# A change to a kernel

A Trainium2 kernel in Tile for eight cores. Each change is traced through the code before it is run; then its result is given, and at the end why.

## The inputs

From the reference program:

~~~python
kernel_name = 'mk_perceiver_d1_seqx_r4_5e67eb'
~~~

The reference program's inputs, by name, type and shape, before any split over the cores:

~~~text
x: bfloat16 [1, 128, 256]
ctx_1024: bfloat16 [1, 12544, 256]
L0_xattn_Wq: bfloat16 [256, 1024]
L0_xattn_Wk: bfloat16 [256, 1024]
L0_xattn_Wv: bfloat16 [256, 1024]
L0_xattn_Wo: bfloat16 [1024, 256]
L0_attn_W_qkv: bfloat16 [768, 256]
L0_attn_proj: bfloat16 [16, 16, 128]
L0_attn_W_out: bfloat16 [256, 256]
L0_attn_b_out: bfloat16 [256]
L0_ffn_gate_w: bfloat16 [16, 256]
L0_ffn_w1: bfloat16 [16, 256, 1024]
L0_ffn_w2: bfloat16 [16, 1024, 256]
~~~

## The kernel

This version passes the check below. Parts that the changes do not touch are left out, as marked.

~~~python
import concourse.bass as bass
from concourse import mybir
BF = mybir.dt.bfloat16
F32 = mybir.dt.float32
ALU = mybir.AluOpType
ACT = mybir.ActivationFunctionType
ENG = mybir.EngineType
MESH = ("core_a", "core_b", "hbm")
GROUPS = [list(range(8))]
NT = 12
E1 = 65
SAFE = (70.0 / 0.125) ** 2
def input_shard_spec():
    return {
        "L0_attn_proj": (MESH, None, None),
        "L0_ffn_w1": (MESH, None, None),
        "L0_ffn_w2": (MESH, None, None),
    }
def kernel(tc, ins, outs):
    nc = tc.nc
    x_d = ins["x"]
    ctx_d = ins["ctx_1024"]
    out_d = outs[0]
    pid = nc.partition_id()
    with tc.sbuf_pool(name="const", bufs=1) as cp, tc.sbuf_pool(name="work", bufs=1) as wp:
        x_sb = cp.tile([128, 256], BF, name="x_sb")
        nc.sync.dma_start(out=x_sb[:], in_=x_d[0])
        ctx_sb = cp.tile([128, NT + 1, 256], BF, name="ctx_sb")
        wq_sb = cp.tile([128, 2, 2, 64], BF, name="wq_sb")
        wk_sb = cp.tile([128, 2, 1024], BF, name="wk_sb")
        wv_sb = cp.tile([128, 2, 1024], BF, name="wv_sb")
        wq_src = ins["L0_xattn_Wq"].rearrange("(c p) (h n) -> p h c n", p=128, h=2)
        wk_src = ins["L0_xattn_Wk"].rearrange("(c p) n -> p c n", p=128)
        wv_src = ins["L0_xattn_Wv"].rearrange("(c p) n -> p c n", p=128)
        def load_ctx(t, n, row):
            nc.sync.dma_start(out=ctx_sb[:, t:t + n, :],
                              in_=ctx_d[0, bass.ds(row, 128 * n), :].rearrange("(t p) d -> p t d", p=128))
        nc.sync.dma_start(out=wk_sb[:, :, 0:512], in_=wk_src[:, :, 0:512])
        for h in range(2):
            nc.sync.dma_start(out=wq_sb[:, h], in_=wq_src[:, h, :, bass.ds(pid * 64, 64)])
        load_ctx(0, 4, pid * 1536)
        nc.sync.dma_start(out=wk_sb[:, :, 512:1024], in_=wk_src[:, :, 512:1024])
        nc.sync.dma_start(out=wv_sb[:, :, 0:512], in_=wv_src[:, :, 0:512])
        load_ctx(4, 4, pid * 1536 + 512)
        load_ctx(8, 4, pid * 1536 + 1024)
        load_ctx(12, 1, (pid // 4) * 128 + 12288)
        nc.sync.dma_start(out=wv_sb[:, :, 512:1024], in_=wv_src[:, :, 512:1024])
        quad = pid % 4
        eps = cp.tile([128, 1], F32, name="eps")
        nc.vector.memset(eps[:], 1e-5)
        lneps = cp.tile([128, 1], F32, name="lneps")
        nc.vector.memset(lneps[:], -18.420680743952367)
        warm = cp.tile([128, 512], BF, name="warm")
        nc.vector.memset(warm[:], 0.0)
        nc.scalar.preload_act_table_set("natural_log_exp_and_others")
        ones = cp.tile([128, 128], BF, name="ones")
        nc.vector.memset(ones[:], 1.0)
        n2 = cp.tile([128, NT + 1], F32, name="n2")
        sc = cp.tile([128, NT + 1], F32, name="sc")
        qn_all = cp.tile([128, 8, 1], F32, name="qn_all")
        fl_all = cp.tile([128, 8, 1], F32, name="fl_all")
        flag = cp.tile([1, 1], mybir.dt.int32, name="flag")
        ident = cp.tile([128, 128], BF, name="ident")
# ... lines 64 to 66 left out
        v_sb = cp.tile([128, NT, 2, 8, E1], BF, name="v_sb")
        nc.vector.memset(v_sb[:, :, :, :, 64:65], 1.0)
        kT = cp.tile([128, 2, 4, NT * 128], BF, name="kT")
        q_x = cp.tile([128, 2, 256], BF, name="q_x")
        wkx = cp.tile([128, 2, 2, 128], BF, name="wkx")
        wvx = cp.tile([128, 2, 2, 128], BF, name="wvx")
        vx_sb = cp.tile([128, 4, E1], BF, name="vx_sb")
        nc.vector.memset(vx_sb[:, :, 64:65], 1.0)
        xfull = cp.tile([128, 2, 8, E1], BF, name="xfull")
        wqk16 = cp.tile([16, 4, 256], BF, name="wqk16")
        wvg = cp.tile([48, 256], BF, name="wvg")
        proj_sb = cp.tile([16, 2, 128], BF, name="proj_sb")
        wout_sb = cp.tile([128, 2, 256], BF, name="wout_sb")
        bout_sb = cp.tile([1, 256], BF, name="bout_sb")
        boutT = cp.tile([128, 2, 1], BF, name="boutT")
        wo_sb = cp.tile([128, 8, 256], BF, name="wo_sb")
        w1_sb = cp.tile([128, 2, 2, 1024], BF, name="w1_sb")
        w2_sb = cp.tile([128, 2, 8, 256], BF, name="w2_sb")
        tri = cp.tile([128, 128], BF, name="tri")
        iota_e = cp.tile([128, 16], mybir.dt.uint32, name="iota_e")
        eoff = cp.tile([1, 16], BF, name="eoff")
        ones_row = cp.tile([1, 128], BF, name="ones_row")
        slot = cp.tile([128, 16, 32], F32, name="slot")
        slotT = cp.tile([64, 8], F32, name="slotT")
        slot_own = cp.tile([128, 2, 10], F32, name="slot_own")
        v1 = cp.tile([128, 2, 17], BF, name="v1")
        eo = cp.tile([64, 256], BF, name="eo")
        eo_all = cp.tile([64, 8, 256], BF, name="eo_all")
        def own_cols(w, i, n):
            return w[:].rearrange("p c (h f) -> p c h f", h=2)[:, :, :, bass.ds(i * n, n)]
        def late_loads(after):
            nc.gpsimd.tensor_copy(out=wqk16[0:1, 0, 0:1], in_=after)
            wqkv = ins["L0_attn_W_qkv"]
            for s in range(2):
                nc.sync.dma_start(out=wqk16[:, 2 * s:2 * s + 2, :],
                                  in_=wqkv[bass.ds(pid * 32 + 256 * s, 32), :].rearrange("(h j) d -> j h d", j=16))
            nc.sync.dma_start(out=wvg[0:32, :], in_=wqkv[bass.ds(pid * 32 + 512, 32), :])
            nc.sync.dma_start(out=wvg[32:48, :], in_=ins["L0_ffn_gate_w"][:, :])
            nc.sync.dma_start(out=proj_sb[:], in_=ins["L0_attn_proj"].rearrange("h j f -> j h f"))
            nc.sync.dma_start(out=wout_sb[:], in_=ins["L0_attn_W_out"].rearrange("(c p) i -> p c i", p=128))
            nc.sync.dma_start(out=bout_sb[:], in_=ins["L0_attn_b_out"][:].unsqueeze(0))
            nc.sync.dma_start(out=boutT[:], in_=ins["L0_attn_b_out"][:].rearrange("(c p one) -> p c one", p=128, one=1))
            for h in range(2):
                nc.sync.dma_start(out=wo_sb[64 * h:64 * h + 64], in_=ins["L0_xattn_Wo"][512 * h:512 * h + 512, :].rearrange("(r p) n -> p r n", p=64))
            for e in range(2):
                nc.sync.dma_start(out=w1_sb[:, e], in_=ins["L0_ffn_w1"][e].rearrange("(c p) f -> p c f", p=128))
                nc.sync.dma_start(out=w2_sb[:, e], in_=ins["L0_ffn_w2"][e].rearrange("(c p) d -> p c d", p=128))
            nc.gpsimd.memset(xfull[:], 0.0)
            nc.gpsimd.tensor_copy(out=wkx[:], in_=own_cols(wk_sb, quad, 128))
            nc.gpsimd.tensor_copy(out=wvx[:], in_=own_cols(wv_sb, quad, 128))
            nc.gpsimd.memset(q_x[:], 0.0)
            for h in range(2):
                for g in range(2):
                    nc.gpsimd.tensor_copy(out=q_x[64 * g:64 * g + 64, h, 128 * g:128 * g + 128],
                                          in_=q_all[h][64 * g:64 * g + 64, bass.ds(quad * 2 + g, 1), :].rearrange("p r l -> p (r l)"))
        def late_constants():
            nc.gpsimd.memset(tri[:], 1.0)
            nc.gpsimd.affine_select(out=tri[:], in_=tri[:], pattern=[[1, 128]], compare_op=ALU.is_ge,
                                    fill=0.0, base=0, channel_multiplier=-1)
            nc.gpsimd.iota(iota_e[:], pattern=[[1, 16]], base=0, channel_multiplier=0)
            nc.gpsimd.iota(eoff[:], pattern=[[128, 16]], base=0, channel_multiplier=0, allow_small_or_imprecise_dtypes=True)
            nc.gpsimd.memset(ones_row[:], 1.0)
            nc.gpsimd.memset(slot[:], -1.0)
            nc.gpsimd.iota(slot[:, :, 0:10], pattern=[[128, 16], [1, 10]], base=1, channel_multiplier=0,
                           allow_small_or_imprecise_dtypes=True)
            nc.gpsimd.tensor_copy(out=slot_own[:], in_=slot[:, bass.ds(pid * 2, 2), 0:10])
            nc.gpsimd.memset(eo_all[:], 0.0)
            nc.gpsimd.memset(slotT[:], -1.0)
            for e in range(2):
                nc.gpsimd.iota(slotT[32 * e:32 * e + 10, :], pattern=[[256, 8]], base=128 * e + 1, channel_multiplier=1,
                               allow_small_or_imprecise_dtypes=True)
        def rstd_of(src, name, st=None):
            if st is None:
                st = wp.tile([128, 6], F32, name=name + "_st", tag=name + "_st")
                nc.vector.bn_stats(out=st[:], in_=src)
            mv = wp.tile([128, 2], F32, name=name + "_mv", tag=name + "_mv")
            nc.vector.bn_aggr(out=mv[:], in_=st[:])
            lnv = wp.tile([128, 1], F32, name=name + "_ln", tag=name + "_ln")
            nc.scalar.activation(out=lnv[:], in_=mv[:, 1:2], func=ACT.Ln, bias=eps[:])
            rstd = wp.tile([128, 1], F32, name=name + "_rs", tag=name + "_rs")
            nc.scalar.activation(out=rstd[:], in_=lnv[:], func=ACT.Exp, scale=-0.5)
            return mv, rstd, lnv
        ctxT = cp.tile([128, 2, (NT + 1) * 128], BF, name="ctxT")
        q_all = [cp.tile([128, 8, 128], BF, name=f"q_all{h}") for h in range(2)]
        wall = cp.tile([128, 2, 544], BF, name="wall")
        gateT = cp.tile([128, 2, 16], BF, name="gateT")
        woutT = cp.tile([128, 2, 256], BF, name="woutT")
        wgT = cp.tile([128, 2, 16], BF, name="wgT")
        bg = cp.tile([1, 16], BF, name="bg")
        recv = [wp.tile([128, 8, E1], BF, name=f"recv{h}") for h in range(2)]
        part = [wp.tile([128, 8, E1], BF, name=f"part{h}") for h in range(2)]
        o_sb = wp.tile([128, 2, 64], BF, name="o_sb")
        oT = wp.tile([128, 128], BF, name="oT")
        oT_all = wp.tile([128, 8, 128], BF, name="oT_all")
        def exchange(dst, src, **kw):
            with tc.collective(replica_groups=GROUPS, shared_outs=[dst], sems=1) as cc:
                inc = cc.remote_dma_broadcast_einops(dst, src, remote_sem=cc.sems[0], **kw)
                cc.wait_inc(cc.sems[0], inc, acquire=[dst])
        with tc.psum_pool(name="pa", bufs=1) as pa, tc.manual_schedule(engines={ENG.PE, ENG.DVE, ENG.Activation, ENG.Pool, ENG.SP}):
            with tc.psum_pool(name="ps", bufs=1) as ps:
                def dummy(n):
                    wps = pa.tile([128, 512], F32, name="wps", tag="u", bufs=2)
                    for _ in range(n):
                        nc.tensor.matmul(wps[:], lhsT=warm[:, 0:128], rhs=warm[:], start=True, stop=True)
                def ctx_transpose(t0, n, act=False, tag="u"):
                    ct_ps = pa.tile([128, 2, 512], BF, name="ct_ps", tag=tag, bufs=2 if tag == "u" else 1)
                    for j in range(n):
                        for c in range(2):
                            nc.tensor.transpose(ct_ps[:, c, 128 * j:128 * j + 128], ctx_sb[:, t0 + j, 128 * c:128 * c + 128], ident[:])
                    if act:
                        nc.scalar.copy(out=ctxT[:, :, 128 * t0:128 * (t0 + n)], in_=ct_ps[:, :, 0:128 * n])
                    else:
                        nc.vector.tensor_copy(out=ctxT[:, :, 128 * t0:128 * (t0 + n)], in_=ct_ps[:, :, 0:128 * n])
                def evacuate(dst, src, act):
                    if act:
                        nc.scalar.copy(out=dst, in_=src)
                    else:
                        nc.vector.tensor_copy(out=dst, in_=src)
                def k_cols(i, h):
                    return lambda c: wk_sb[:, c, 512 * h + 128 * i:512 * h + 128 * i + 128]
                def k_pair(i, h, g, act):
                    k_ps = ps.tile([128, 2, 512], F32, name="kk_ps", tag="S", bufs=2)
                    for j in range(2):
                        for c in range(2):
                            nc.tensor.matmul(k_ps[:, j, :], lhsT=k_cols(i + j, h)(c), rhs=ctxT[:, c, 512 * g:512 * g + 512],
                                             start=c == 0, stop=c == 1)
                    evacuate(kT[:, h, i:i + 2, 512 * g:512 * g + 512], k_ps[:], act)
                def k_unit(i, h, g, act):
                    k_ps = pa.tile([128, 512], F32, name="k_ps", tag="u", bufs=2)
                    for c in range(2):
                        nc.tensor.matmul(k_ps[:], lhsT=k_cols(i, h)(c), rhs=ctxT[:, c, 512 * g:512 * g + 512], start=c == 0, stop=c == 1)
                    evacuate(kT[:, h, i, 512 * g:512 * g + 512], k_ps[:], act)
                def v_unit(t, h, act):
                    v_ps = pa.tile([128, 512], F32, name="v_ps", tag="u", bufs=2)
                    for c in range(2):
                        nc.tensor.matmul(v_ps[:], lhsT=ctxT[:, c, 128 * t:128 * t + 128], rhs=wv_sb[:, c, 512 * h:512 * h + 512],
                                         start=c == 0, stop=c == 1)
                    evacuate(v_sb[:, t, h, :, 0:64], v_ps[:].rearrange("p (r d) -> p r d", r=8), act)
                k_units = [(i, h, g) for h in range(2) for g in range(NT // 4) for i in range(4)][4:]
                v_units = [(t, h) for h in range(2) for t in range(NT)]
                def next_k(act=False):
                    if k_units:
                        k_unit(*k_units.pop(0), act)
                def next_v(act=False):
                    if v_units:
                        v_unit(*v_units.pop(0), act)
                def norms(t0, t1):
                    for t in range(t0, t1):
                        nsq = wp.tile([128, 256], BF, name="nsq", tag="nsq", bufs=2)
                        nc.scalar.activation(out=nsq[:], in_=ctx_sb[:, t, :], func=ACT.Square, accum_out=n2[:, t:t + 1])
                ok = wp.tile([128, NT + 1], F32, name="ok")
                qm2 = wp.tile([128, 1], F32, name="qm2")
                def scales(t0, t1):
                    nc.vector.tensor_scalar(out=ok[:, t0:t1], in0=n2[:, t0:t1], scalar1=qm2[:], scalar2=SAFE, op0=ALU.mult, op1=ALU.is_lt)
                    nc.vector.tensor_scalar(out=sc[:, t0:t1], in0=ok[:, t0:t1], scalar1=0.125, scalar2=None, op0=ALU.mult)
                mv, rstd, _ = rstd_of(x_sb[:], "ln1")
                xn = wp.tile([128, 256], BF, name="xn")
                nc.vector.tensor_scalar(out=xn[:], in0=x_sb[:], scalar1=mv[:, 0:1], scalar2=rstd[:], op0=ALU.subtract, op1=ALU.mult)
                wqd = wp.tile([128, 2, 2, 2, 64], BF, name="wqd")
                nc.gpsimd.tensor_copy(out=wqd[:], in_=wq_sb[:].unsqueeze(3).to_broadcast([128, 2, 2, 2, 64]))
                dummy(5)
                tp = pa.tile([128, 2, 128], BF, name="tp", tag="acc0")
                for c in range(2):
                    nc.tensor.transpose(tp[:, c, :], xn[:, 128 * c:128 * c + 128], ident[:])
                xnT = wp.tile([128, 2, 128], BF, name="xnT")
                nc.vector.tensor_copy(out=xnT[:], in_=tp[:])
                ctx_transpose(0, 2, True)
                q_ps = pa.tile([128, 2, 128], F32, name="q_ps", tag="acc0")
                for h in range(2):
                    for c in range(2):
                        nc.tensor.matmul(q_ps[:, h, :], lhsT=wqd[:, h, c].rearrange("p two d -> p (two d)"),
                                         rhs=xnT[:, c, :], start=c == 0, stop=c == 1)
                q_own = wp.tile([128, 2, 128], BF, name="q_own")
                nc.vector.tensor_copy(out=q_own[:], in_=q_ps[:])
                ctx_transpose(2, 2)
                wko = wp.tile([128, 2, 128], BF, name="wko")
                nc.vector.tensor_copy(out=wko[:].rearrange("p c (h d) -> p c h d", h=2), in_=own_cols(wk_sb, pid, 64))
                wkt_ps = pa.tile([128, 2, 128], BF, name="wkt_ps", tag="acc1")
                for c in range(2):
                    nc.tensor.transpose(wkt_ps[:, c, :], wko[:, c, :], ident[:])
                wkT = wp.tile([128, 2, 128], BF, name="wkT")
                nc.vector.tensor_copy(out=wkT[:], in_=wkt_ps[:])
                k_pair(0, 0, 0, True)
                qt_own = wp.tile([128, 2, 2, 128], BF, name="qt_own")
                for h in range(2):
                    qt_ps = pa.tile([128, 2, 128], F32, name="qt_ps", tag=f"acc{h}")
                    for c in range(2):
                        nc.tensor.matmul(qt_ps[:, c, :], lhsT=wkT[64 * h:64 * h + 64, c, :],
                                         rhs=q_own[64 * h:64 * h + 64, h, :], start=True, stop=True)
                    nc.vector.tensor_copy(out=qt_own[:, h], in_=qt_ps[:])
                sq = wp.tile([128, 2, 2, 128], BF, name="sq")
                nc.vector.tensor_tensor(out=sq[:], in0=qt_own[:], in1=qt_own[:], op=ALU.mult)
                norms(0, 2)
                k_pair(2, 0, 0, True)
                qn_ps = pa.tile([128, 2, 128], F32, name="qn_ps", tag="acc0")
                for c in range(2):
                    nc.tensor.matmul(qn_ps[:], lhsT=ones[:], rhs=sq[:, :, c, :], start=c == 0, stop=c == 1)
                qn = wp.tile([128, 1], F32, name="qn")
                nc.vector.tensor_reduce(out=qn[:], in_=qn_ps[:].rearrange("p h l -> p (h l)"), axis=mybir.AxisListType.X, op=ALU.max)
                with tc.collective(replica_groups=GROUPS, shared_outs=[q_all[0][:], q_all[1][:], qn_all[:]], sems=3) as cc:
                    incs = [cc.remote_dma_broadcast_einops(q_all[h][:], q_own[:, h, :], remote_sem=cc.sems[h], repeat="R p f -> S p R f")
                            for h in range(2)]
                    incs.append(cc.remote_dma_broadcast_einops(qn_all[:], qn[:], remote_sem=cc.sems[2], repeat="R p f -> S p R f"))
# ... lines 270 to 273 left out
                next_v(False)
                next_v(True)
                next_v(False)
                ctx_transpose(4, 4, tag="acc1")
                nc.vector.tensor_reduce(out=qm2[:], in_=qn_all[:].rearrange("p r f -> p (r f)"), axis=mybir.AxisListType.X, op=ALU.max)
                scales(0, 2)
                wqc = wp.tile([16, 4, 256], BF, name="wqc")
                wvc = wp.tile([48, 256], BF, name="wvc")
                sm = wp.tile([48, 6], F32, name="sm")
                wc = wp.tile([48, 6], F32, name="wc")
                def prep0():
                    nc.vector.tensor_reduce(out=sm[:, 4:5], in_=wvg[:], axis=mybir.AxisListType.X, op=ALU.add)
                    for i in range(4):
                        nc.vector.tensor_reduce(out=sm[0:16, i:i + 1], in_=wqk16[:, i, :], axis=mybir.AxisListType.X, op=ALU.add)
                    nc.vector.tensor_scalar(out=wc[0:16, 0:4], in0=sm[0:16, 0:4], scalar1=1.0 / 256, scalar2=None, op0=ALU.mult)
                    nc.vector.tensor_scalar(out=wc[:, 4:5], in0=sm[:, 4:5], scalar1=1.0 / 256, scalar2=None, op0=ALU.mult)
                    for i in range(4):
                        nc.gpsimd.tensor_scalar(out=wqc[:, i, :], in0=wqk16[:, i, :], scalar1=wc[0:16, i:i + 1], scalar2=None, op0=ALU.subtract)
                    nc.gpsimd.tensor_scalar(out=wvc[:], in0=wvg[:], scalar1=wc[:, 4:5], scalar2=None, op0=ALU.subtract)
                def av(acc, t, h, p_sb):
                    for r in range(8):
                        o = 512 * (r % 2) + 128 * (r // 2)
                        nc.tensor.matmul(acc[r // 4][:, (r % 4) * E1:(r % 4 + 1) * E1], lhsT=p_sb[:, o:o + 128],
                                         rhs=v_sb[:, t, h, r, :], start=(t == 0 and r % 4 == 0), stop=(t == NT - 1),
                                         skip_group_check=True)
                def score(t, h, split=False):
                    p_sb = wp.tile([128, 1024], BF, name="p_sb", tag="p_sb", bufs=5)
                    s_ps = ps.tile([128, 2, 512], F32, name="s_ps", tag="S", bufs=2)
# ... lines 302 to 312 left out
                def extra_kv():
                    vx_ps = pa.tile([128, 256], F32, name="vx_ps", tag="u", bufs=2)
# ... lines 315 to 318 left out
                    kx_ps = pa.tile([128, 2, 128], F32, name="kx_ps", tag="u", bufs=2)
# ... lines 320 to 322 left out
                    kx = wp.tile([128, 2, 128], BF, name="kx")
                    nc.vector.tensor_copy(out=kx[:], in_=kx_ps[:])
                    return kx
                def extra_scores(kx):
                    sx_ps = pa.tile([128, 2, 2, 128], F32, name="sx_ps", tag="u", bufs=2)
                    for h in range(2):
                        nc.tensor.matmul(sx_ps[:, h], lhsT=kx[:, h, :], rhs=q_x[:, h, :], start=True, stop=True)
                    px = wp.tile([128, 2, 2, 128], BF, name="px")
                    nc.scalar.activation(out=px[:].rearrange("p h r l -> p (h r l)"), in_=sx_ps[:].rearrange("p h r l -> p (h r l)"), func=ACT.Exp,
                                         scale=sc[:, NT:NT + 1])
                    return px
                def extra_av(px):
                    ax_ps = pa.tile([128, 2, 2, E1], F32, name="ax_ps", tag="u", bufs=2)
                    for h in range(2):
                        for r in range(2):
                            nc.tensor.matmul(ax_ps[:, h, r, :], lhsT=px[:, h, r, :], rhs=vx_sb[:, 2 * h + r, :], start=True, stop=True)
                    nc.vector.tensor_copy(out=xfull[:, :, bass.ds(quad * 2, 2), :], in_=ax_ps[:])
                def normalise(h, o):
                    rden = wp.tile([128, 1], F32, name="rden", tag="rden", bufs=2)
                    nc.vector.reciprocal(out=rden[:], in_=o[:, 64:65])
                    nc.vector.tensor_scalar(out=o_sb[:, h, :], in0=o[:, 0:64], scalar1=rden[:], scalar2=None, op0=ALU.mult)
                def merge(h):
                    o_ps = pa.tile([128, E1], F32, name="o_ps", tag="u", bufs=2)
                    for r in range(8):
                        nc.tensor.matmul(o_ps[:], lhsT=ident[:], rhs=recv[h][:, r, :], start=r == 0, stop=r == 7)
                    normalise(h, o_ps[:])
                def safety_flag():
                    okr = wp.tile([128, 1], BF, name="okr")
                    nc.vector.tensor_reduce(out=okr[:], in_=fl_all[:].rearrange("p r f -> p (r f)"), axis=mybir.AxisListType.X, op=ALU.min)
                    fl_ps = pa.tile([1, 1], F32, name="fl_ps", tag="u", bufs=2)
                    nc.tensor.matmul(fl_ps[:], lhsT=okr[:], rhs=ones[:, 0:1], start=True, stop=True)
                    nc.vector.tensor_scalar(out=flag[:], in0=fl_ps[:], scalar1=127.5, scalar2=None, op0=ALU.is_lt)
                def head_out(h):
                    w = slice(64 * h, 64 * h + 64)
                    ot_ps = pa.tile([128, 128], BF, name="ot_ps", tag="u", bufs=2)
                    if h == 0:
                        nc.tensor.transpose(ot_ps[0:64, :], o_sb[:, 0, :], ident[:])
                    else:
                        nc.tensor.transpose(ot_ps[:], o_sb[:].rearrange("p h d -> p (h d)"), ident[:])
                    nc.vector.tensor_copy(out=oT[w, :], in_=ot_ps[w, :])
                    exchange(oT_all[w], oT[w, :], repeat="R p f -> S p R f")
                def flush(h, acc):
                    for b in range(2):
                        dst = part[h][:, 4 * b:4 * b + 4, :]
                        src = acc[b][:].rearrange("p (r e) -> p r e", r=4)
                        if h == 0:
                            nc.vector.tensor_tensor(out=dst, in0=src, in1=xfull[:, 0, 4 * b:4 * b + 4, :], op=ALU.add)
                        elif b == 0:
                            nc.vector.tensor_copy(out=dst, in_=src)
                        else:
                            nc.scalar.copy(out=dst, in_=src)
                    exchange(recv[h][:], part[h][:], rearrange="R p S f -> S p R f")
                accs = [[pa.tile([128, 4 * E1], F32, name=f"acc{b}", tag=f"acc{b}") for b in range(2)], None]
                pend = []
                for i in range(NT):
                    h, t = divmod(2 * i, NT)
                    p_sb = [score(t, h), score(t + 1, h, i == NT - 1)]
                    if i == NT // 2 + 1:
                        accs[1] = [pa.tile([128, 4 * E1], F32, name=f"accb{b}", tag="acc%d" % b) for b in range(2)]
                    if i == NT - 1:
                        for b in range(2):
                            nc.tensor.matmul(accs[1][b][:], lhsT=ident[:], rhs=xfull[:, 1, 4 * b:4 * b + 4, :].rearrange("p r e -> p (r e)"),
                                             start=False, stop=False, skip_group_check=True)
                    if i == 0:
                        norms(2, 4)
                        ctx_transpose(8, 4, tag="acc1")
                        ctx_transpose(12, 1, tag="acc0")
                        scales(2, 4)
                    units = "k" * (2 if i < 10 else 0) + "v" * ([2, 2, 1, 1, 1][i] if i < 5 else 2)
                    units = {"kkv": "kvk", "kkvv": "kvkv"}.get(units, units)
                    n = 0
                    for u in units[:2]:
                        next_k(n == 1) if u == "k" else next_v(n == 1)
# ... lines 396 to 413 left out
                    if i == 3:
                        okm = wp.tile([128, 1], F32, name="okm")
# ... lines 416 to 429 left out
            with tc.psum_pool(name="pt", bufs=1) as pt:
                d_ps = pt.tile([128, 512], F32, name="d_ps")
                warming = [True]
                def dummy(n, w=512):
                    for _ in range(n if warming[0] else 0):
                        nc.tensor.matmul(d_ps[:, 0:w], lhsT=warm[:, 0:128], rhs=warm[:, 0:w], start=True, stop=True)
                def project():
                    for r in range(8):
                        y_mm(oT_all[:, r, :], wo_sb[:, r, :], stop=r == 7)
                y_ps = pa.tile([128, 256], F32, name="y_ps", tag="acc1")
                def y_mm(lhsT, rhs, start=False, stop=False):
                    nc.tensor.matmul(y_ps[:], lhsT=lhsT, rhs=rhs, start=start, stop=stop, skip_group_check=True)
                def prep1(s):
                    wf_ps = pt.tile([128, 2, 2, 128], F32, name="wf_ps", tag="kq"[s])
                    for c in range(2):
                        for h in range(2):
                            nc.tensor.matmul(wf_ps[:, c, h, :], lhsT=wqc[:, 2 * s + h, 128 * c:128 * c + 128],
                                             rhs=proj_sb[:, h, :], start=True, stop=True)
                    o = 288 if s == 0 else 0
                    nc.scalar.copy(out=wall[:, :, o:o + 256], in_=wf_ps[:].rearrange("p c h f -> p c (h f)"))
                def prep2():
                    wt_ps = pt.tile([128, 2, 512], BF, name="wt_ps", tag="lg")
                    for c in range(2):
                        nc.tensor.transpose(wt_ps[:, c, 0:48], wvc[:, 128 * c:128 * c + 128], ident[0:48, 0:48])
                        for k in range(2):
                            nc.tensor.transpose(wt_ps[:, c, 128 + 128 * k:256 + 128 * k], wout_sb[:, k, 128 * c:128 * c + 128], ident[:])
                    nc.scalar.copy(out=wall[:, :, 256:288], in_=wt_ps[:, :, 0:32])
                    nc.scalar.copy(out=gateT[:], in_=wt_ps[:, :, 32:48])
                    nc.scalar.copy(out=woutT[:], in_=wt_ps[:, :, 128:384])
                def prep3():
                    wg_ps = pt.tile([128, 3, 16], F32, name="wg_ps", tag="k")
                    for ci in range(2):
                        for co in range(2):
                            nc.tensor.matmul(wg_ps[:, ci, :], lhsT=wout_sb[:, co, 128 * ci:128 * ci + 128], rhs=gateT[:, co, :],
                                             start=co == 0, stop=co == 1)
                    for co in range(2):
                        nc.tensor.matmul(wg_ps[0:1, 2, :], lhsT=boutT[:, co, :], rhs=gateT[:, co, :], start=co == 0, stop=co == 1)
                    nc.scalar.copy(out=wgT[:], in_=wg_ps[:, 0:2, :])
                    nc.scalar.copy(out=bg[:], in_=wg_ps[0:1, 2, :])
                def finish_layers():
                    xb = wp.tile([128, 256], BF, name="xb", tag="xb")
                    nc.vector.tensor_copy(out=xb[:], in_=y_ps[:])
                    t1_ps = pa.tile([128, 2, 128], BF, name="t1_ps", tag="acc0")
# ... lines 473 to 476 left out
                    ez = wp.tile([128, 1], F32, name="ez", tag="ez")
                    nc.scalar.activation(out=ez[:], in_=lnv1[:], func=ACT.Exp, scale=0.5, bias=lneps[:])
                    xbT = wp.tile([128, 2, 128], BF, name="xbT", tag="xbT")
                    nc.vector.tensor_copy(out=xbT[:], in_=t1_ps[:])
                    hb = wp.tile([128, 1], F32, name="hb", tag="hb")
                    nc.vector.tensor_scalar(out=hb[:], in0=lnv1[:], scalar1=0.5, scalar2=None, op0=ALU.mult)
                    q_ps = pt.tile([128, 256], F32, name="q_ps", tag="q")
                    for c in range(2):
                        nc.tensor.matmul(q_ps[:], lhsT=xbT[:, c, :], rhs=wall[:, c, 288:544], start=c == 0, stop=c == 1)
                    k_ps = pt.tile([128, 288], F32, name="k_ps", tag="k")
                    for c in range(2):
                        nc.tensor.matmul(k_ps[:], lhsT=xbT[:, c, :], rhs=wall[:, c, 0:288], start=c == 0, stop=c == 1)
                    lg_ps = pt.tile([128, 16], F32, name="lg_ps", tag="lg")
# ... lines 490 to 494 left out
                    km = wp.tile([128, 256], F32, name="km", tag="km")
                    qm = wp.tile([128, 256], F32, name="qm", tag="qm")
                    ke = wp.tile([128, 256], F32, name="ke", tag="ke")
                    qe = wp.tile([128, 256], F32, name="qe", tag="qe")
                    kp = wp.tile([128, 256], BF, name="kp", tag="kp")
                    qp = wp.tile([128, 256], BF, name="qp", tag="qp")
# ... lines 501 to 509 left out
                    qpt_ps = pa.tile([128, 2, 128], BF, name="qpt_ps", tag="u", bufs=2)
                    for h in range(2):
                        nc.tensor.transpose(qpt_ps[:, h, :], qp[:, 128 * h:128 * h + 128], ident[:])
                    kv_ps = pa.tile([128, 2, 17], F32, name="kv_ps", tag="acc0")
# ... lines 514 to 516 left out
                    qpT = wp.tile([128, 2, 128], BF, name="qpT", tag="qpT")
                    nc.vector.tensor_copy(out=qpT[:], in_=qpt_ps[:])
                    kv = wp.tile([128, 2, 17], BF, name="kv", tag="kv")
                    nc.scalar.copy(out=kv[:], in_=kv_ps[:])
                    a_ps = pa.tile([128, 2, 17], F32, name="a_ps", tag="u", bufs=2)
# ... lines 522 to 524 left out
                    z = wp.tile([128, 2], F32, name="z", tag="z")
                    nc.vector.tensor_scalar(out=z[:], in0=a_ps[:, :, 16], scalar1=ez[:], scalar2=None, op0=ALU.add)
                    rz = wp.tile([128, 2], F32, name="rz", tag="rz")
                    nc.vector.reciprocal(out=rz[:], in_=z[:])
                    a_sb = wp.tile([128, 2, 16], BF, name="a_sb", tag="a_sb")
                    nc.vector.tensor_tensor(out=a_sb[:], in0=a_ps[:, :, 0:16], in1=rz[:].unsqueeze(2).to_broadcast([128, 2, 16]), op=ALU.mult)
                    a_all = wp.tile([128, 8, 32], BF, name="a_all", tag="a_all")
                    exchange(a_all[:], a_sb[:].rearrange("p h d -> p (h d)"), repeat="R p f -> S p R f")
                    at_ps = pa.tile([128, 2, 128], BF, name="at_ps", tag="acc0")
# ... lines 534 to 536 left out
                    aT = wp.tile([128, 2, 128], BF, name="aT", tag="aT")
# ... lines 538 to 542 left out
                    mx8 = wp.tile([128, 8], F32, name="mx8", tag="mx8")
                    ix8 = wp.tile([128, 8], mybir.dt.uint32, name="ix8", tag="ix8")
                    nc.vector.max(out=mx8[:], in_=lg_ps[:])
                    nc.vector.max_index(out=ix8[:], in_max=mx8[:], in_values=lg_ps[:])
                    lg = wp.tile([128, 16], F32, name="lg", tag="lg")
                    nc.scalar.copy(out=lg[:], in_=lg_ps[:])
                    st3 = wp.tile([128, 6], F32, name="st3", tag="st3")
                    nc.vector.bn_stats(out=st3[:], in_=y_ps[:])
                    mask = wp.tile([128, 16], BF, name="mask", tag="mask")
                    nc.vector.tensor_tensor(out=mask[:], in0=iota_e[:], in1=ix8[:, 0:1].to_broadcast([128, 16]), op=ALU.is_equal)
                    mv3, rs3, _ = rstd_of(None, "ln3", st3)
                    rk_ps = pa.tile([128, 16], F32, name="rk_ps", tag="u", bufs=2)
# ... lines 555 to 558 left out
                    x2c = wp.tile([128, 256], BF, name="x2c", tag="x2c")
                    nc.vector.tensor_scalar(out=x2c[:], in0=y_ps[:], scalar1=mv3[:, 0:1], scalar2=None, op0=ALU.subtract)
                    pos = wp.tile([128, 1], F32, name="pos", tag="pos")
                    scr = wp.tile([128, 16], F32, name="scr", tag="scr")
                    nc.vector.scalar_tensor_tensor(out=scr[:], in0=rk_ps[:], scalar=1.0, in1=mask[:], op0=ALU.mult, op1=ALU.mult, accum_out=pos[:])
                    d_own = wp.tile([128, 20], BF, name="d_own", tag="d_own")
                    nc.vector.tensor_scalar(out=d_own[:], in0=slot_own[:].rearrange("p e c -> p (e c)"), scalar1=pos[:], scalar2=rs3[:],
                                            op0=ALU.is_equal, op1=ALU.mult)
                    dp_ps = pa.tile([128, 2, 20], F32, name="dp_ps", tag="acc0")
# ... lines 568 to 570 left out
                    dp = wp.tile([128, 2, 20], BF, name="dp", tag="dp")
                    nc.vector.tensor_copy(out=dp[:], in_=dp_ps[:])
                    hT = wp.tile([128, 2, 8, 10], BF, name="hT", tag="hT")
                    for e in range(2):
                        h_ps = pt.tile([128, 8, 10], F32, name="h_ps", tag="kq"[e])
# ... lines 576 to 580 left out
                    pe128 = wp.tile([128, 1], F32, name="pe128", tag="pe128")
                    nc.vector.tensor_scalar(out=pe128[:], in0=ix8[:, 0:1], scalar1=128.0, scalar2=None, op0=ALU.mult)
                    prk = wp.tile([128, 1], F32, name="prk", tag="prk")
                    nc.vector.tensor_tensor(out=prk[:], in0=pos[:], in1=pe128[:], op=ALU.subtract)
                    pdiag = wp.tile([128, 2, 128], BF, name="pdiag", tag="pdiag")
                    nc.vector.tensor_scalar(out=pdiag[:, 0, :], in0=ident[:], scalar1=pe128[:], scalar2=None, op0=ALU.mult)
                    nc.vector.tensor_scalar(out=pdiag[:, 1, :], in0=ident[:], scalar1=prk[:], scalar2=None, op0=ALU.mult)
                    pt_ps = pt.tile([64, 128], F32, name="pt_ps", tag="lg")
                    for i in range(2):
                        nc.tensor.matmul(pt_ps[:], lhsT=ones[:, 0:64], rhs=pdiag[:, i, :], start=i == 0, stop=i == 1)
                    eo_ps = [pa.tile([128, 256], F32, name="eo_ps", tag="u", bufs=2) for e in range(2)]
# ... lines 592 to 595 left out
                    nmx = wp.tile([128, 1], F32, name="nmx", tag="nmx")
                    nc.vector.tensor_scalar(out=nmx[:], in0=mx8[:, 0:1], scalar1=rs3[:], scalar2=-1.0, op0=ALU.mult, op1=ALU.mult)
                    le = wp.tile([128, 16], F32, name="le", tag="le")
                    lsum = wp.tile([128, 1], F32, name="lsum", tag="lsum")
                    x2 = wp.tile([128, 256], F32, name="x2", tag="x2")
                    nc.vector.tensor_copy(out=x2[:], in_=y_ps[:])
                    dT = wp.tile([64, 8, 128], BF, name="dT", tag="dT")
# ... lines 603 to 607 left out
                    wgt = wp.tile([128, 1], F32, name="wgt", tag="wgt")
# ... lines 609 to 615 left out
                    f_ps = pt.tile([128, 256], F32, name="f_ps", tag="k")
                    for r in range(8):
                        nc.tensor.matmul(f_ps[:], lhsT=dT[:, r, :], rhs=eo_all[:, r, :], start=r == 0, stop=r == 7)
                    o_fin = wp.tile([128, 256], BF, name="o_fin", tag="o_fin")
# ... lines 620 to 635 left out
                with tc.If(unsafe > 0):
                    warming[0] = False
                    wvo = wp.tile([128, 2, 128], BF, name="wvo")
                    nc.gpsimd.tensor_copy(out=wvo[:].rearrange("p c (h d) -> p c h d", h=2), in_=own_cols(wv_sb, pid, 64))
                    rmax = wp.tile([128, 2], F32, name="rmax")
                    nc.vector.memset(rmax[:], -1e30)
                    oacc = wp.tile([128, 2, E1], F32, name="oacc")
                    nc.vector.memset(oacc[:], 0.0)
                    with tc.For_i(0, 98, 1) as it:
                        cx = wp.tile([128, 256], BF, name="cx")
                        nc.sync.dma_start(out=cx[:], in_=ctx_d[0, bass.ds(it * 128, 128), :])
                        cxt_ps = pa.tile([128, 2, 128], BF, name="cxt_ps", tag="acc0")
                        for c in range(2):
                            nc.tensor.transpose(cxt_ps[:, c, :], cx[:, 128 * c:128 * c + 128], ident[:])
                        cxT = wp.tile([128, 2, 128], BF, name="cxT")
                        nc.vector.tensor_copy(out=cxT[:], in_=cxt_ps[:])
                        ve_ps = pt.tile([128, 128], F32, name="ve_ps", tag="k")
                        for c in range(2):
                            nc.tensor.matmul(ve_ps[:], lhsT=cxT[:, c, :], rhs=wvo[:, c, :], start=c == 0, stop=c == 1)
                        ve = wp.tile([128, 2, E1], BF, name="ve")
                        nc.vector.memset(ve[:, :, 64:65], 1.0)
                        nc.vector.tensor_copy(out=ve[:, :, 0:64], in_=ve_ps[:].rearrange("p (h d) -> p h d", h=2))
                        for h in range(2):
                            se_ps = pt.tile([128, 128], F32, name="se_ps", tag="q")
                            for c in range(2):
                                nc.tensor.matmul(se_ps[:], lhsT=qt_own[:, h, c, :], rhs=cxT[:, c, :], start=c == 0, stop=c == 1)
                            tm = wp.tile([128, 1], F32, name="tm", tag="tm")
                            nc.vector.tensor_reduce(out=tm[:], in_=se_ps[:], axis=mybir.AxisListType.X, op=ALU.max)
                            nm = wp.tile([128, 1], F32, name="nm", tag="nm")
                            nc.vector.tensor_scalar(out=nm[:], in0=tm[:], scalar1=0.125, scalar2=rmax[:, h:h + 1], op0=ALU.mult, op1=ALU.max)
                            nc.vector.tensor_scalar(out=nm[:], in0=nm[:], scalar1=-1.0, scalar2=None, op0=ALU.mult)
                            fix = wp.tile([128, 1], F32, name="fix", tag="fix")
                            nc.scalar.activation(out=fix[:], in_=rmax[:, h:h + 1], func=ACT.Exp, bias=nm[:])
                            nc.vector.tensor_scalar(out=rmax[:, h:h + 1], in0=nm[:], scalar1=-1.0, scalar2=None, op0=ALU.mult)
                            pe = wp.tile([128, 128], BF, name="pe", tag="pe")
                            nc.scalar.activation(out=pe[:], in_=se_ps[:], func=ACT.Exp, scale=0.125, bias=nm[:])
                            pet_ps = pa.tile([128, 128], BF, name="pet_ps", tag="u", bufs=2)
                            nc.tensor.transpose(pet_ps[:], pe[:], ident[:])
                            peT = wp.tile([128, 128], BF, name="peT", tag="peT")
                            nc.vector.tensor_copy(out=peT[:], in_=pet_ps[:])
                            oe_ps = pa.tile([128, E1], F32, name="oe_ps", tag="u", bufs=2)
# ... lines 677 to 685 left out
~~~

## The check

Each version is built for the chip and then run in the instruction-level simulator with its race detector on. The run must end, and the outputs must be finite and agree with the reference within bounds. A version can fail by a data race, a semaphore race, a deadlock, NaN or inf, wrong values, a read of memory that it has not written, or a refusal by the build. The simulator fills memory that was never written with NaN and refuses most reads of bytes that still belong to an earlier tile. Tile gives a tile its slot at its first write; tiles of one tag take their slots in the order in which the code first writes them, while other ready work may be reordered; a deadlock over slots is found when the kernel is built.

## Change 1, to the kernel above

~~~diff
--- before.py
+++ after.py
@@ -25,25 +25,26 @@
     with tc.sbuf_pool(name="const", bufs=1) as cp, tc.sbuf_pool(name="work", bufs=1) as wp:
         x_sb = cp.tile([128, 256], BF, name="x_sb")
         nc.sync.dma_start(out=x_sb[:], in_=x_d[0])
+        nc.scalar.preload_act_table_set("natural_log_exp_and_others")
         ctx_sb = cp.tile([128, NT + 1, 256], BF, name="ctx_sb")
-        wq_sb = cp.tile([128, 2, 2, 64], BF, name="wq_sb")
+        wq_sb = cp.tile([128, 4, 64], BF, name="wq_sb")
+        wko = cp.tile([128, 4, 64], BF, name="wko")
         wk_sb = cp.tile([128, 2, 1024], BF, name="wk_sb")
         wv_sb = cp.tile([128, 2, 1024], BF, name="wv_sb")
-        wq_src = ins["L0_xattn_Wq"].rearrange("(c p) (h n) -> p h c n", p=128, h=2)
         wk_src = ins["L0_xattn_Wk"].rearrange("(c p) n -> p c n", p=128)
         wv_src = ins["L0_xattn_Wv"].rearrange("(c p) n -> p c n", p=128)
-        def load_ctx(t, n, row):
-            nc.sync.dma_start(out=ctx_sb[:, t:t + n, :],
-                              in_=ctx_d[0, bass.ds(row, 128 * n), :].rearrange("(t p) d -> p t d", p=128))
-        nc.sync.dma_start(out=wk_sb[:, :, 0:512], in_=wk_src[:, :, 0:512])
-        for h in range(2):
-            nc.sync.dma_start(out=wq_sb[:, h], in_=wq_src[:, h, :, bass.ds(pid * 64, 64)])
-        load_ctx(0, 4, pid * 1536)
+        def load_ctx(eng, t, n, row):
+            eng.dma_start(out=ctx_sb[:, t:t + n, :],
+                          in_=ctx_d[0, bass.ds(row, 128 * n), :].rearrange("(t p) d -> p t d", p=128))
+        nc.scalar.dma_start(out=wk_sb[:, :, 0:512], in_=wk_src[:, :, 0:512])
+        for dst, name in ((wq_sb, "Wq"), (wko, "Wk")):
+            nc.sync.dma_start(out=dst[:], in_=ins["L0_xattn_" + name].rearrange("(p c) (h n) -> p (c h) n", c=2, h=2)[:, :, bass.ds(pid * 64, 64)])
+        load_ctx(nc.scalar, 0, 4, nc.scalar.partition_id() * 1536)
+        nc.sync.dma_start(out=wv_sb[:, :, 0:512], in_=wv_src[:, :, 0:512])
+        load_ctx(nc.sync, 4, 4, pid * 1536 + 512)
         nc.sync.dma_start(out=wk_sb[:, :, 512:1024], in_=wk_src[:, :, 512:1024])
-        nc.sync.dma_start(out=wv_sb[:, :, 0:512], in_=wv_src[:, :, 0:512])
-        load_ctx(4, 4, pid * 1536 + 512)
-        load_ctx(8, 4, pid * 1536 + 1024)
-        load_ctx(12, 1, (pid // 4) * 128 + 12288)
+        load_ctx(nc.sync, 8, 4, pid * 1536 + 1024)
+        load_ctx(nc.sync, 12, 1, (pid // 4) * 128 + 12288)
         nc.sync.dma_start(out=wv_sb[:, :, 512:1024], in_=wv_src[:, :, 512:1024])
         quad = pid % 4
         eps = cp.tile([128, 1], F32, name="eps")
@@ -52,7 +53,6 @@
         nc.vector.memset(lneps[:], -18.420680743952367)
         warm = cp.tile([128, 512], BF, name="warm")
         nc.vector.memset(warm[:], 0.0)
-        nc.scalar.preload_act_table_set("natural_log_exp_and_others")
         ones = cp.tile([128, 128], BF, name="ones")
         nc.vector.memset(ones[:], 1.0)
         n2 = cp.tile([128, NT + 1], F32, name="n2")
@@ -222,47 +222,42 @@
                 mv, rstd, _ = rstd_of(x_sb[:], "ln1")
                 xn = wp.tile([128, 256], BF, name="xn")
                 nc.vector.tensor_scalar(out=xn[:], in0=x_sb[:], scalar1=mv[:, 0:1], scalar2=rstd[:], op0=ALU.subtract, op1=ALU.mult)
-                wqd = wp.tile([128, 2, 2, 2, 64], BF, name="wqd")
-                nc.gpsimd.tensor_copy(out=wqd[:], in_=wq_sb[:].unsqueeze(3).to_broadcast([128, 2, 2, 2, 64]))
-                dummy(5)
+                dummy(7)
                 tp = pa.tile([128, 2, 128], BF, name="tp", tag="acc0")
                 for c in range(2):
-                    nc.tensor.transpose(tp[:, c, :], xn[:, 128 * c:128 * c + 128], ident[:])
+                    nc.tensor.transpose(tp[:, c, :], xn[:].rearrange("p (k c) -> p c k", c=2)[:, c, :], ident[:])
                 xnT = wp.tile([128, 2, 128], BF, name="xnT")
                 nc.vector.tensor_copy(out=xnT[:], in_=tp[:])
-                ctx_transpose(0, 2, True)
+                wkt_ps = pa.tile([128, 2, 128], BF, name="wkt_ps", tag="acc1")
+                for c in range(2):
+                    nc.tensor.transpose(wkt_ps[:, c, :], wko[:, 2 * c:2 * c + 2, :].rearrange("p h d -> p (h d)"), ident[:])
+                wkT = wp.tile([128, 2, 128], BF, name="wkT")
+                nc.vector.tensor_copy(out=wkT[:], in_=wkt_ps[:])
                 q_ps = pa.tile([128, 2, 128], F32, name="q_ps", tag="acc0")
                 for h in range(2):
-                    for c in range(2):
-                        nc.tensor.matmul(q_ps[:, h, :], lhsT=wqd[:, h, c].rearrange("p two d -> p (two d)"),
-                                         rhs=xnT[:, c, :], start=c == 0, stop=c == 1)
+                    for g in range(2):
+                        for c in range(2):
+                            nc.tensor.matmul(q_ps[64 * g:64 * g + 64, h, :], lhsT=wq_sb[:, 2 * c + h, :], rhs=xnT[:, c, :],
+                                             start=c == 0, stop=c == 1)
                 q_own = wp.tile([128, 2, 128], BF, name="q_own")
                 nc.vector.tensor_copy(out=q_own[:], in_=q_ps[:])
+                ctx_transpose(0, 2, True)
                 ctx_transpose(2, 2)
-                wko = wp.tile([128, 2, 128], BF, name="wko")
-                nc.vector.tensor_copy(out=wko[:].rearrange("p c (h d) -> p c h d", h=2), in_=own_cols(wk_sb, pid, 64))
-                wkt_ps = pa.tile([128, 2, 128], BF, name="wkt_ps", tag="acc1")
-                for c in range(2):
-                    nc.tensor.transpose(wkt_ps[:, c, :], wko[:, c, :], ident[:])
-                wkT = wp.tile([128, 2, 128], BF, name="wkT")
-                nc.vector.tensor_copy(out=wkT[:], in_=wkt_ps[:])
+                qt_ps = pa.tile([128, 2, 2, 128], F32, name="qt_ps", tag="acc1")
+                for h in range(2):
+                    for c in range(2):
+                        nc.tensor.matmul(qt_ps[:, h, c, :], lhsT=wkT[64 * h:64 * h + 64, c, :],
+                                         rhs=q_own[64 * h:64 * h + 64, h, :], start=True, stop=True)
+                sq = wp.tile([128, 2, 2, 128], BF, name="sq")
+                nc.scalar.activation(out=sq[:].rearrange("p h c l -> p (h c l)"), in_=qt_ps[:].rearrange("p h c l -> p (h c l)"), func=ACT.Square)
                 k_pair(0, 0, 0, True)
-                qt_own = wp.tile([128, 2, 2, 128], BF, name="qt_own")
-                for h in range(2):
-                    qt_ps = pa.tile([128, 2, 128], F32, name="qt_ps", tag=f"acc{h}")
-                    for c in range(2):
-                        nc.tensor.matmul(qt_ps[:, c, :], lhsT=wkT[64 * h:64 * h + 64, c, :],
-                                         rhs=q_own[64 * h:64 * h + 64, h, :], start=True, stop=True)
-                    nc.vector.tensor_copy(out=qt_own[:, h], in_=qt_ps[:])
-                sq = wp.tile([128, 2, 2, 128], BF, name="sq")
-                nc.vector.tensor_tensor(out=sq[:], in0=qt_own[:], in1=qt_own[:], op=ALU.mult)
-                norms(0, 2)
-                k_pair(2, 0, 0, True)
                 qn_ps = pa.tile([128, 2, 128], F32, name="qn_ps", tag="acc0")
                 for c in range(2):
                     nc.tensor.matmul(qn_ps[:], lhsT=ones[:], rhs=sq[:, :, c, :], start=c == 0, stop=c == 1)
                 qn = wp.tile([128, 1], F32, name="qn")
                 nc.vector.tensor_reduce(out=qn[:], in_=qn_ps[:].rearrange("p h l -> p (h l)"), axis=mybir.AxisListType.X, op=ALU.max)
+                k_pair(2, 0, 0, False)
+                norms(0, 2)
                 with tc.collective(replica_groups=GROUPS, shared_outs=[q_all[0][:], q_all[1][:], qn_all[:]], sems=3) as cc:
                     incs = [cc.remote_dma_broadcast_einops(q_all[h][:], q_own[:, h, :], remote_sem=cc.sems[h], repeat="R p f -> S p R f")
                             for h in range(2)]
@@ -271,12 +266,14 @@
                         cc.wait_inc(cc.sems[i], incs[i], acquire=[t[:]])
                 late_loads(q_all[1][0:1, 0, 0:1])
                 late_constants()
-                next_v(False)
                 next_v(True)
                 next_v(False)
-                ctx_transpose(4, 4, tag="acc1")
+                norms(2, 4)
+                ctx_transpose(4, 4, tag="acc0")
+                next_v(True)
+                qt_own = wp.tile([128, 2, 2, 128], BF, name="qt_own")
                 nc.vector.tensor_reduce(out=qm2[:], in_=qn_all[:].rearrange("p r f -> p (r f)"), axis=mybir.AxisListType.X, op=ALU.max)
-                scales(0, 2)
+                scales(0, 4)
                 wqc = wp.tile([16, 4, 256], BF, name="wqc")
                 wvc = wp.tile([48, 256], BF, name="wvc")
                 sm = wp.tile([48, 6], F32, name="sm")
@@ -384,15 +381,14 @@
                             nc.tensor.matmul(accs[1][b][:], lhsT=ident[:], rhs=xfull[:, 1, 4 * b:4 * b + 4, :].rearrange("p r e -> p (r e)"),
                                              start=False, stop=False, skip_group_check=True)
                     if i == 0:
-                        norms(2, 4)
-                        ctx_transpose(8, 4, tag="acc1")
-                        ctx_transpose(12, 1, tag="acc0")
-                        scales(2, 4)
+                        nc.vector.tensor_copy(out=qt_own[:], in_=qt_ps[:])
+                        ctx_transpose(8, 4, tag="acc0")
+                        ctx_transpose(12, 1, tag="acc1")
                     units = "k" * (2 if i < 10 else 0) + "v" * ([2, 2, 1, 1, 1][i] if i < 5 else 2)
                     units = {"kkv": "kvk", "kkvv": "kvkv"}.get(units, units)
                     n = 0
                     for u in units[:2]:
-                        next_k(n == 1) if u == "k" else next_v(n == 1)
+                        next_k() if u == "k" else next_v()
                         n += 1
                     for a in pend:
                         av(accs[a[1]], *a)
@@ -644,21 +640,22 @@
                     with tc.For_i(0, 98, 1) as it:
                         cx = wp.tile([128, 256], BF, name="cx")
                         nc.sync.dma_start(out=cx[:], in_=ctx_d[0, bass.ds(it * 128, 128), :])
-                        cxt_ps = pa.tile([128, 2, 128], BF, name="cxt_ps", tag="acc0")
+                        cxt_ps = pa.tile([128, 2, 2, 128], BF, name="cxt_ps", tag="acc0")
                         for c in range(2):
-                            nc.tensor.transpose(cxt_ps[:, c, :], cx[:, 128 * c:128 * c + 128], ident[:])
-                        cxT = wp.tile([128, 2, 128], BF, name="cxT")
+                            nc.tensor.transpose(cxt_ps[:, 0, c, :], cx[:, 128 * c:128 * c + 128], ident[:])
+                            nc.tensor.transpose(cxt_ps[:, 1, c, :], cx[:].rearrange("p (k c) -> p c k", c=2)[:, c, :], ident[:])
+                        cxT = wp.tile([128, 2, 2, 128], BF, name="cxT")
                         nc.vector.tensor_copy(out=cxT[:], in_=cxt_ps[:])
                         ve_ps = pt.tile([128, 128], F32, name="ve_ps", tag="k")
                         for c in range(2):
-                            nc.tensor.matmul(ve_ps[:], lhsT=cxT[:, c, :], rhs=wvo[:, c, :], start=c == 0, stop=c == 1)
+                            nc.tensor.matmul(ve_ps[:], lhsT=cxT[:, 0, c, :], rhs=wvo[:, c, :], start=c == 0, stop=c == 1)
                         ve = wp.tile([128, 2, E1], BF, name="ve")
                         nc.vector.memset(ve[:, :, 64:65], 1.0)
                         nc.vector.tensor_copy(out=ve[:, :, 0:64], in_=ve_ps[:].rearrange("p (h d) -> p h d", h=2))
                         for h in range(2):
                             se_ps = pt.tile([128, 128], F32, name="se_ps", tag="q")
                             for c in range(2):
-                                nc.tensor.matmul(se_ps[:], lhsT=qt_own[:, h, c, :], rhs=cxT[:, c, :], start=c == 0, stop=c == 1)
+                                nc.tensor.matmul(se_ps[:], lhsT=qt_own[:, h, c, :], rhs=cxT[:, 1, c, :], start=c == 0, stop=c == 1)
                             tm = wp.tile([128, 1], F32, name="tm", tag="tm")
                             nc.vector.tensor_reduce(out=tm[:], in_=se_ps[:], axis=mybir.AxisListType.X, op=ALU.max)
                             nm = wp.tile([128, 1], F32, name="nm", tag="nm")
~~~

### Trace

1. The diff, hunk by hunk.
   - Loads: the table preload moves to the front. `wq_sb` becomes [128,4,64]. `wko` becomes a loaded `cp` tile. `wk_sb` half 0 and context tiles 0-3 go to the ACT queue.
   - Later preload line removed.
   - Query prologue: `wqd` is gone; `xn` is transposed with stride 2; `q_ps` is written in 64-partition halves (tag acc0); `wkt_ps` is moved (acc1); `qt_ps` becomes one [128,2,2,128] F32 tile (acc1); `sq` is made by ACT from PSUM; `k_pair(2,0,0)` evacuates on DVE.
   - After the exchange: V units are reordered, `norms(2,4)` and `scales(0,4)` come earlier, `ctx_transpose(4,4)` uses acc0, and `qt_own` is declared.
   - Trip i == 0: `qt_own` is copied from `qt_ps`, with transposes on acc0, then acc1. Interleaved K/V evacuations all go to DVE.
   - Unsafe loop: `cxt_ps` and `cxT` gain a natural and a permuted copy.

2. Are the new weight loads laid out consistently? `"(p c) (h n) -> p (c h) n"` takes row 2p+c and column 512h+n. With row length 1024 the offset is 1024c+512h, so (c h) merges into one step of 512, count 4. Index 2c+h is therefore correct. The slice starts at pid*64, at most 448, and ends at 512. Each partition receives 4×64 elements, which is the tile's shape. This closes.

3. Does the contraction pair matching features? `xn[:].rearrange("p (k c) -> p c k", c=2)[:, c, :]` transposes to xnT[k,c,l] = xn[l,2k+c]. The weight is `wq_sb[:, 2 * c + h, :]`, whose partition k is row 2k+c. The sum over k and c covers all 256 features once. `wko[:, 2 * c:2 * c + 2, :]` transposes to rows 64h+d and columns p, with feature 2p+c. Thus qt holds feature 2p+c, and its square sum over p and c is unchanged by the permutation. In the unsafe loop `cxT[:, 1, c, :]` uses the same permutation, while values use `cxT[:, 0, c, :]` with `wvo` in the old order. Values agree.

4. Is the split `q_ps` write legal? `lhsT=wq_sb[:, 2 * c + h, :]` is [128,64], and the output starts at partition 0 or 64, both allowed column positions. Each (h,g) group runs c=0 with start, then c=1, before the next group begins. A later start clears bits of finished columns, not data. Both g use K=128, hence all row groups. The Trainium skill's PSUM page lets different column tiles use one bank on disjoint partitions. `q_own` again holds the query in both halves. No fault here.

5. The `qt_ps` matmuls need their array positions. The old code made a tile per h with tag `f"acc{h}"`, so h=0 wrote the acc0 bank and h=1 the acc1 bank. The new tile holds 2×2×128×4 = 2048 bytes per partition, exactly one bank. The four instructions are:
   - h=0, c=0: `lhsT=wkT[0:64, 0, :]`, rhs `q_own[0:64, 0, :]`; K=64, row tile 0, bank bytes 0-511.
   - h=0, c=1: row tile 0, bytes 512-1023.
   - h=1, c=0: `wkT[64:128, 0, :]`, `q_own[64:128, 1, :]`; row tile 64, bytes 1024-1535.
   - h=1, c=1: row tile 64, bytes 1536-2047.
   All four write output partitions 0-127, hence all four quadrants of that bank.

6. Can the second and third of these overlap? Their inputs are `wkT` and `q_own`, each produced by one DVE copy for both h, so h=1 acquires no wait that h=0 lacks. No other PE instruction stands between them. The Trainium skill's TensorE page says matmuls in different row groups run concurrently, starting about 4 ns apart; completion in program order does not stop the overlap. At N=128 each streams at least about 53 ns, so the writes coincide. The PSUM page says different row tiles may not access one bank at the same time and that software must keep them apart, with a measured collision at four or more fp32 columns. Here there are 128.

7. Does Tile's automatic ordering supply the separation? Its bank tracker orders two different engines; two TensorE instructions get only queue order, which is explicitly insufficient across row tiles. Distinct columns do not help, because the conflict is by bank and quadrant. The later `sq` read waits for the matmuls, but nothing waits between them. The suspicion is followed to a PSUM bank conflict.

8. Does the acc1 lifetime deadlock? Its order is `wkt_ps`, `qt_ps`, context tile 12, then `accs[0][1]`. `qt_ps` is last read by the DVE copy at i=0, written before `ctx_transpose(12, 1, tag="acc1")`. At i=0 `pend` is empty, so no `av` comes first. The acc0 order is `tp`, `q_ps`, `qn_ps`, context 4-7, context 8-11, `accs[0][0]`; each is read before its successor is written. No cycle.

9. Remaining moved work. `norms(0, 2)` and `norms(2, 4)` fill n2[0:4] before `scales(0, 4)`. V units 0, 1 and 2 still number three and read ctxT 0-2, written by the two early transposes. K units for g=1 read ctxT 4-7, written before the loop. `qt_own` is filled at i=0 before the unsafe branch. `score` and `extra_kv` are partly left out and are not guessed at.

10. Are the moved operands legal? ACT may read PSUM for the Square. DVE reads the two-bank `k_ps` in one instruction, which trn2 permits. `cxt_ps` is 1024 bytes, inside acc0's bank. Removing `wqd` frees 1024 bytes per partition and `cxT` adds 512, so SBUF does not tighten. The ACT-queue load obtains its own partition id from `nc.scalar`.

11. Weighing: layouts, slots and producers close. The merged `qt_ps` places row tiles 0 and 64 back to back in one bank with no wait, on the prologue path every core runs. The expected first failure is a PSUM bank conflict reported as a data race at the h=0 to h=1 boundary of those matmuls; wrong sums would be a consequence, not the first symptom.

Verdict before the run: it fails with a data race (chance of passing: 10 in 100).

### Result

The version failed with a data race.

~~~text
concourse.bass_interp.WorkerRaceCondition: Worker process crashed during simulation: 1 (exit code 1), 2 (exit code 1), 3 (exit code 1), 4 (exit code 1), 5 (exit code 1), 6 (exit code 1), 7 (exit code 1), 8 (exit code 1)
Worker 1 raised bass_rust.PsumBankConflict: PSUM bank conflict (core 0): PE WRITE(qt_ps_249) and the earlier PE WRITE(qt_ps_249) both use PSUM bank 3, partitions 0-31, and nothing orders them: the earlier instruction is PE instruction #58 and engine PE is only synchronized with PE instructions through #38. PSUM collision: two Tensor Engine matmuls from different row tiles (stationary operands at SBUF partitions 0 and 64, tiling mode 64x128) write the same PSUM bank quadrant (partitions 0-127 and 0-127) without ordering. The PE array runs different row tiles of one tiling mode concurrently; on  [cut]
Prior Instruction I-251 :  PE Matmult out=[dt.float32@qt_ps_249_set+128:[[512, 128], [1, 128]]] in=[dt.bfloat16@q_own_235_set:[[256, 64], [1, 128]], dt.bfloat16@wkT_224_set+128:[[256, 64], [1, 128]]] start_tensor_calc=True stop_tensor_calc=True tile_size=(64, 128) tile_position=(0, 0) ldweights=False  layer=timed_kernel
Current Instruction I-252 :  PE Matmult out=[dt.float32@qt_ps_249_set+256:[[512, 128], [1, 128]]] in=[dt.bfloat16@q_own_235_set+16512:[[256, 64], [1, 128]], dt.bfloat16@wkT_224_set+16384:[[256, 64], [1, 128]]] start_tensor_calc=True stop_tensor_calc=True tile_size=(64, 128) tile_position=(64, 0) ldweights=False  layer=timed_kernel
Prior Instruction Traceback:
File "kernel.py", line 249, in kernel
nc.tensor.matmul(qt_ps[:, h, c, :], lhsT=wkT[64 * h:64 * h + 64, c, :],
~~~

## Trying a fix

Steps 5 to 7 found this. I-251 is h=0, c=1 at tile_position (0, 0), and I-252 is h=1, c=0 at (64, 0); both write `qt_ps_249` in bank 3. The rest of the conflict sentence is cut. Keeping both heads' stationary weights in partitions 0-63 removes the second row tile.

~~~diff
--- before.py
+++ after.py
@@ -229,8 +229,9 @@
                 xnT = wp.tile([128, 2, 128], BF, name="xnT")
                 nc.vector.tensor_copy(out=xnT[:], in_=tp[:])
-                wkt_ps = pa.tile([128, 2, 128], BF, name="wkt_ps", tag="acc1")
-                for c in range(2):
-                    nc.tensor.transpose(wkt_ps[:, c, :], wko[:, 2 * c:2 * c + 2, :].rearrange("p h d -> p (h d)"), ident[:])
-                wkT = wp.tile([128, 2, 128], BF, name="wkT")
+                wkt_ps = pa.tile([64, 2, 2, 128], BF, name="wkt_ps", tag="acc1")
+                for h in range(2):
+                    for c in range(2):
+                        nc.tensor.transpose(wkt_ps[:, h, c, :], wko[:, 2 * c + h, :], ident[:])
+                wkT = wp.tile([64, 2, 2, 128], BF, name="wkT")
                 nc.vector.tensor_copy(out=wkT[:], in_=wkt_ps[:])
                 q_ps = pa.tile([128, 2, 128], F32, name="q_ps", tag="acc0")
@@ -247,6 +248,6 @@
                 for h in range(2):
                     for c in range(2):
-                        nc.tensor.matmul(qt_ps[:, h, c, :], lhsT=wkT[64 * h:64 * h + 64, c, :],
-                                         rhs=q_own[64 * h:64 * h + 64, h, :], start=True, stop=True)
+                        nc.tensor.matmul(qt_ps[:, h, c, :], lhsT=wkT[:, h, c, :],
+                                         rhs=q_own[0:64, h, :], start=True, stop=True)
                 sq = wp.tile([128, 2, 2, 128], BF, name="sq")
                 nc.scalar.activation(out=sq[:].rearrange("p h c l -> p (h c l)"), in_=qt_ps[:].rearrange("p h c l -> p (h c l)"), func=ACT.Square)
~~~

All four `qt_ps` matmuls now use row tile 0, so queue order suffices. `q_own` holds each head in both halves, and index 2c+h selects the same weight columns as before. `wkt_ps` takes 1024 bytes of its bank; `wkT` grows by 512 bytes per partition, equal to the saving from removing `wqd` less `cxT`'s growth. The first run stopped early, so a fault in later moved work or the left-out lines is the main remaining risk. Chance of passing: 80 in 100.

The patched version passed the check.

The run confirms that row tile 0 for both heads closes the conflict and that the rebuilt `wkT` layout gives accepted outputs; the patched version was not run on a chip. The patch cures the fault and keeps the merged `qt_ps`, its single Square and the late `qt_own` copy. It gives up the overlap of the two heads' `qt_ps` matmuls, and it makes four `wko` transposes instead of two.

## Why change 1 failed

The deciding rule, from the Trainium skill's PSUM page, goes by bank and quadrant: matmuls of different row tiles must not write one bank at the same time, whatever their columns. Before the change `tag=f"acc{h}"` gave each head a bank of its own.

The fault is real on a chip: the PSUM page reports error 1004 for such writes at four or more fp32 columns per matmul, and here there are 128.

The trace in hindsight. Steps 5 to 7 decided the case, and step 11 named the boundary between h=0 and h=1 at which the check stopped.

The first run stopped at this conflict, so it did not settle all of the other closings. The patched version keeps the permuted loads and the split `q_ps` of steps 2 to 4, and its pass supports them for the query; only the layout of `wkT` after the transposes differs. In the printed lines the feature order of `wko` matters to the output only in the unsafe branch, and the text does not show whether the run took it. Step 9 set `score` and `extra_kv` aside as partly left out.

To carry over. When a change merges PSUM tiles, check whether matmuls of one tiling mode whose stationary operands start at different SBUF partitions, such as 0 and 64, now write the same bank and quadrants with no wait or explicit drain between them; disjoint columns and queue order on TensorE do not separate them.
